# A change to a kernel

A Trainium2 kernel in Tile. Each change is traced through the code before it is run; then its result is given, and at the end why.

## The inputs

From the reference program:

~~~python
kernel_name = 'mk_adj_resnorm_d2_adj_512_b29884'
def setup_inputs(seed: int = 0):
    np.random.seed(seed)
    _w = jnp.asarray
    def _rec_inputs():
        import jax
        import jax.numpy as jnp
        _gk = jax.random.key(seed)
        x = -0.0005207 + 1.001 * jax.random.normal(jax.random.fold_in(_gk, 1), (4096, 512), jnp.float32)
        _a = jax.random.bernoulli(jax.random.fold_in(_gk, 2), 0.0078125, (4096, 4096))
        _af = _a.astype(jnp.float32)
        adj = _af
        return x, adj
    x, adj = _rec_inputs()
    def _L0_gnn_setup():
        import jax, jax.numpy as jnp
        import numpy as np
        N = 4096
        IN = 512
        D = 128
        H = 4
        SLOPE = 0.2
        NEG = -1e+30
        key = jax.random.key(seed)
        ks = jax.random.split(key, 8)
        stdv = 1.0 / np.sqrt(H * D)
        inputs = jax.random.normal(ks[0], (N, IN), jnp.float32)
        adjacency = jax.random.randint(ks[1], (N, N), 0, 2).astype(jnp.float32)
        weight = jax.random.uniform(ks[2], (IN, H * D), jnp.float32, -stdv, stdv)
        weight_u = jax.random.uniform(ks[3], (H, D, 1), jnp.float32, -1.0, 1.0)
        weight_v = jax.random.uniform(ks[4], (H, D, 1), jnp.float32, -1.0, 1.0)
        bias = jax.random.uniform(ks[5], (1, H * D), jnp.float32, -stdv, stdv)
        proj_w = jax.random.normal(ks[6], (IN, H * D), jnp.float32) * 0.02
        proj_b = jnp.zeros((H * D,), jnp.float32)
        return {'inputs': inputs, 'adjacency': adjacency, 'weight': weight, 'weight_u': weight_u, 'weight_v': weight_v, 'bias': bias, 'proj_w': proj_w, 'proj_b': proj_b}
    _L0_gnn_all = _L0_gnn_setup()
    _L0_gnn_in = {k: v for k, v in _L0_gnn_all.items() if k in ('weight', 'weight_u', 'weight_v', 'bias', 'proj_w', 'proj_b', )}
    del _L0_gnn_all
    def _L1_gnn_setup():
        import jax, jax.numpy as jnp
        import numpy as np
        N = 4096
        INPUT_DIM = 512
        KEY_DIM = 64
        OUT_DIM = 512
        N_HEADS = 8
        IDENTITY_BIAS = 0.01
        MASK_VAL = 1e+16
        def _xavier(key, shape, gain=np.sqrt(2.0)):
            std = gain * np.sqrt(2.0 / (shape[-2] + shape[-1]))
            return jax.random.normal(key, shape, dtype=jnp.float32) * np.float32(std)
        key = jax.random.key(seed)
        kx, ka, kk, kq, kv, ko = jax.random.split(key, 6)
        node_matrix = jax.random.normal(kx, (N, INPUT_DIM), dtype=jnp.float32)
        adjacency_matrix = jax.random.bernoulli(ka, 0.01, (N, N)).astype(jnp.float32)
        Wks = _xavier(kk, (N_HEADS, INPUT_DIM, KEY_DIM))
        Wqs = _xavier(kq, (N_HEADS, INPUT_DIM, KEY_DIM))
        Wvs = _xavier(kv, (N_HEADS, INPUT_DIM, KEY_DIM))
        Wo = _xavier(ko, (N_HEADS, KEY_DIM, OUT_DIM))
        return {'node_matrix': node_matrix, 'adjacency_matrix': adjacency_matrix, 'Wks': Wks, 'Wqs': Wqs, 'Wvs': Wvs, 'Wo': Wo}
    _L1_gnn_all = _L1_gnn_setup()
    _L1_gnn_in = {k: v for k, v in _L1_gnn_all.items() if k in ('Wks', 'Wqs', 'Wvs', 'Wo', )}
    del _L1_gnn_all
    return {
        "x": x,
        "adj": adj,
        "L0_gnn_weight": _L0_gnn_in["weight"],
        "L0_gnn_weight_u": _L0_gnn_in["weight_u"],
        "L0_gnn_weight_v": _L0_gnn_in["weight_v"],
        "L0_gnn_bias": _L0_gnn_in["bias"],
        "L0_gnn_proj_w": _L0_gnn_in["proj_w"],
        "L0_gnn_proj_b": _L0_gnn_in["proj_b"],
        "L1_gnn_Wks": _L1_gnn_in["Wks"],
        "L1_gnn_Wqs": _L1_gnn_in["Wqs"],
        "L1_gnn_Wvs": _L1_gnn_in["Wvs"],
        "L1_gnn_Wo": _L1_gnn_in["Wo"],
    }
~~~

## The kernel

This version passes the check below. Parts that the changes do not touch are left out, as marked.

~~~python
from contextlib import ExitStack
import concourse.bass as bass
import concourse.tile as tile
from concourse import mybir
from concourse.masks import make_identity
from concourse._compat import with_exitstack
F32 = mybir.dt.float32
BF16 = mybir.dt.bfloat16
I32 = mybir.dt.int32
F8 = mybir.dt.float8e4
AF = mybir.ActivationFunctionType
ALU = mybir.AluOpType
AX = mybir.AxisListType
DRAM = bass.MemoryType.DRAM
PSUM = bass.MemoryType.PSUM
P = 128
EPS = 1e-5
NEG = -1e30
SLOPE = 0.2
MASK_VAL = 1e16
IDENTITY_BIAS = 0.01
LOWEST = -3.0e38
F_MAX = 40.0
SUM_MIN = 1e-20
SUM_MAX = 1e30
class Later:
    def __init__(self):
        self.n = 0
        self.todo = []
    def at(self, steps, fn):
        self.todo.append((self.n + steps, fn))
    def step(self):
        self.n += 1
        due = [fn for n, fn in self.todo if n <= self.n]
        self.todo = [(n, fn) for n, fn in self.todo if n > self.n]
        for fn in due:
            fn()
    def flush(self):
        while self.todo:
            self.step()
# ... lines 41 to 57 left out
):
    nc = tc.nc
    N, D = x.shape
    H0, D0, _ = weight_u.shape
    H1, _, KD = wks.shape
    NT = N // P
    NG = NT // 4
    KC = D // P
    PW = 1024
    NP = N // PW
    BT = PW // P
    LA = 6
    HP = P // KD
    const = ctx.enter_context(tc.tile_pool(name="gconst", bufs=1))
    small = ctx.enter_context(tc.tile_pool(name="gsmall", bufs=3))
    dram = ctx.enter_context(tc.tile_pool(name="gdram", bufs=1, space=DRAM))
    ident = const.tile([P, P], F32, name="ident")
    make_identity(nc, ident)
    minus_half = const.tile([P, 1], F32, name="minus_half")
    nc.gpsimd.memset(minus_half, -0.5)
    base_d = [dram.tile([P, D], F32, name=f"base_d{i}") for i in range(NT)]
    x1_d = [dram.tile([P, D], F32, name=f"x1_d{i}") for i in range(NT)]
    q_d = [dram.tile([P, KC, 4, P], F32, name=f"q_d{g}") for g in range(NG)]
    def rows(src, g):
        return src[g * 4 * P:(g + 1) * 4 * P, :].rearrange("(t p) d -> p t d", p=P)
    def on_all_partitions(src, n):
        return bass.AP(tensor=src.tensor, offset=src.offset, ap=[[0, P], [1, n]])
    def layernorm(dst, y):
        st = small.tile([P, 6], F32, name="bn_st")
        nc.vector.bn_stats(st, y)
        mv = small.tile([P, 2], F32, name="bn_mv")
        nc.vector.bn_aggr(mv, st)
        ve = small.tile([P, 1], F32, name="bn_ve")
        nc.gpsimd.tensor_scalar(ve, mv[:, 1:2], EPS, None, op0=ALU.add)
        rs = small.tile([P, 1], F32, name="bn_rs")
        nc.gpsimd.tensor_tensor(rs, ve, minus_half, op=ALU.pow)
        nc.vector.tensor_scalar(dst, y, mv[:, 0:1], rs, op0=ALU.subtract, op1=ALU.mult)
    def transpose_group(dst, src, psum, tag):
        for c in range(KC):
            p = psum.tile([P, 4, P], F32, name=tag)
            for t in range(4):
                nc.tensor.transpose(p[:, t, :], src[:, t, c * P:(c + 1) * P], ident)
            if c % 2:
                nc.vector.tensor_copy(dst[:, c, :], p.rearrange("p t r -> p (t r)"))
            else:
                nc.scalar.activation(dst[:, c, :], p.rearrange("p t r -> p (t r)"), AF.Copy)
    def attention(heads, width, values, front, finish, ring, work, psum, copy_engine):
        pending = []
        state = {}
        def drain():
            if pending:
                pending.pop(0)()
        def products(i, h, c, k, pt):
            def go():
                o = state[i]["o"]
                for b in range(4):
                    j = c * BT + k * 4 + b
                    nc.tensor.matmul(o[:, h * width:(h + 1) * width], pt[:, b, :],
                                     values[:, j, h * width:(h + 1) * width],
                                     start=(j == 0), stop=(j == NT - 1))
                if h == heads - 1 and j == NT - 1:
                    s = state.pop(i)
                    finish(i, s["o"], s["nm"], s["sums"])
            return go
        def back(i, h, c):
            s = state[i]
            if h == 0 and c == 0:
                s["o"] = psum.tile([P, heads * width], F32, name="o_ps", bufs=1)
# ... lines 126 to 128 left out
            for k in range(BT // 4):
                p = psum.tile([P, 4, P], F32, name="t_ps", bufs=2)
# ... lines 131 to 133 left out
                pt = work.tile([P, 4, P], F32, name="pt", bufs=3)
# ... lines 135 to 141 left out
        for n in range(len(steps) + LA):
            if n < len(steps):
                i, h, c = steps[n]
                if h == 0 and c == 0:
                    state[i] = {
                        "nm": small.tile([P, heads], F32, name="nm"),
                        "sums": small.tile([P, heads, NP], F32, name="sums"),
                    }
                if c == 0:
                    mx = small.tile([P, NP], F32, name="mx")
                z = ring.tile([P, PW], F32, name="z")
# ... lines 153 to 161 left out
    def one_over_sums(sums, heads):
        total = small.tile([P, heads], F32, name="total")
        nc.vector.tensor_reduce(total, sums, AX.X, ALU.add)
        rinv = small.tile([P, heads], F32, name="rinv")
        nc.vector.reciprocal(rinv, total)
        return rinv
    with tc.tile_pool(name="l0", bufs=1) as l0:
        support = l0.tile([P, NT, D], F32, name="support")
        f1_b = l0.tile([P, H0, N], F32, name="f1_b")
        f2 = l0.tile([P, NT, H0], F32, name="f2")
        with tc.tile_pool(name="l0s", bufs=2) as sp, \
                tc.tile_pool(name="l0sp", bufs=2, space=PSUM) as ps:
            w_sb = sp.tile([P, KC, D], F32, name="w_sb", bufs=1)
            pw_sb = sp.tile([P, KC, D], F32, name="pw_sb", bufs=1)
            uv = sp.tile([P, 2, D], F32, name="uv", bufs=1)
            bb = sp.tile([P, 2, D], F32, name="bb", bufs=1)
            xs = {}
            def load_x(g):
                xs[g] = sp.tile([P, 4, D], F32, name="x_sb")
                nc.sync.dma_start(xs[g], rows(x, g))
# ... lines 182 to 189 left out
            for g in range(NG):
# ... lines 191 to 193 left out
                xT = sp.tile([P, KC, 4 * P], F32, name="xT")
                transpose_group(xT, xg, ps, "t_ps")
                f1 = sp.tile([P, 4, H0], F32, name="f1")
                for t in range(4):
                    i = 4 * g + t
                    s_ps = ps.tile([P, D], F32, name="s_ps")
# ... lines 200 to 202 left out
                    b_ps = ps.tile([P, D], F32, name="b_ps")
# ... lines 204 to 207 left out
                    for k, f in ((0, f1[:, t, :]), (1, f2[:, i, :])):
                        prod = sp.tile([P, H0, D0], F32, name="prod")
# ... lines 210 to 212 left out
                    base = sp.tile([P, D], F32, name="base")
# ... lines 214 to 216 left out
                for h in range(H0):
                    p = ps.tile([P, 4, P], F32, name="f_ps")
# ... lines 219 to 223 left out
        with tc.tile_pool(name="l0w", bufs=2) as wp, \
                tc.tile_pool(name="l0r", bufs=LA + 2) as ring, \
                tc.tile_pool(name="l0p", bufs=1, space=PSUM) as ps:
            adjs = {}
            bases = {}
            def load_adj(i, c):
                adjs[i, c] = wp.tile([P, PW], F32, name="adj_sb", bufs=NP + 1)
                nc.sync.dma_start(adjs[i, c], adj[i * P:(i + 1) * P, c * PW:(c + 1) * PW])
            def front0(i, h, c, z, m):
                if i == 0 and h == 0:
                    load_adj(0, c)
                if h == 1 and c == 0:
                    bases[i] = wp.tile([P, D], F32, name="y0")
# ... lines 237 to 242 left out
                pen = wp.tile([P, PW], F32, name="pen")
# ... lines 244 to 249 left out
            def finish0(i, o, nm, sums):
                rinv = one_over_sums(sums, H0)
                nc.vector.scalar_tensor_tensor(rinv, nm, -NEG, rinv, op0=ALU.not_equal,
                                               op1=ALU.mult)
                agg = wp.tile([P, H0, D0], F32, name="agg", bufs=1)
                nc.vector.tensor_mul(agg, o.rearrange("p (h d) -> p h d", h=H0),
                                     rinv[:, :, None].to_broadcast([P, H0, D0]))
                y = bases.pop(i)
                nc.vector.tensor_add(y, y, agg.rearrange("p h d -> p (h d)"))
                layernorm(y, y)
                nc.sync.dma_start(x1_d[i], y)
            attention(H0, D0, support, front0, finish0, ring, wp, ps, lambda k: "scalar")
    with tc.tile_pool(name="l1", bufs=1) as l1:
        kT = l1.tile([P, KC, N], F32, name="kT")
        v = l1.tile([P, NT, D], F32, name="v")
        wo_sb = l1.tile([P, KC, D], F32, name="wo_sb")
        nc.scalar.dma_start(wo_sb, wo.rearrange("(c a) k e -> (a k) c e", a=HP))
        with tc.tile_pool(name="l1s", bufs=2) as sp, \
                tc.tile_pool(name="l1sp", bufs=2, space=PSUM) as ps:
            w3 = {}
            for name, src in (("wk", wks), ("wv", wvs), ("wq", wqs)):
                w3[name] = sp.tile([P, KC, H1, KD], F32, name=name, bufs=1)
# ... lines 272 to 276 left out
            def load_x1(g):
                x1s[g] = sp.tile([P, 4, D], F32, name="x1_sb")
                for t in range(4):
                    nc.sync.dma_start(x1s[g][:, t, :], x1_d[4 * g + t])
            load_x1(0)
            for g in range(NG):
                if g + 1 < NG:
                    load_x1(g + 1)
                xT = sp.tile([P, KC, 4 * P], F32, name="x1T", bufs=1)
                transpose_group(xT, x1s.pop(g), ps, "t_ps")
                qg = sp.tile([P, KC, 4 * P], F32, name="q_sb", bufs=1)
                for m in range(KC):
                    k_ps = ps.tile([P, 4 * P], F32, name="k_ps")
# ... lines 290 to 293 left out
                    q_ps = ps.tile([P, 4 * P], F32, name="q_ps")
# ... lines 295 to 299 left out
                for t in range(4):
                    v_ps = ps.tile([P, D], F32, name="v_ps")
# ... lines 302 to 305 left out
        with tc.tile_pool(name="l1w", bufs=2) as wp, \
                tc.tile_pool(name="l1r", bufs=LA + 2) as ring, \
                tc.tile_pool(name="l1p", bufs=1, space=PSUM) as ps:
# ... lines 309 to 311 left out
            def load_q(i):
                qs[i] = wp.tile([P, KC, P], F32, name="qT")
                nc.sync.dma_start(qs[i], q_d[i // 4][:, :, i % 4, :])
            def load_pen(i, c):
                a = wp.tile([P, PW], F32, name="pen_sb", bufs=NP + 1)
                nc.sync.dma_start(a, adj[i * P:(i + 1) * P, c * PW:(c + 1) * PW])
                d = i * P - c * PW
                diag = 0 <= d < PW
                if diag:
                    nc.vector.tensor_tensor(a[:, d:d + P], a[:, d:d + P], ident, op=ALU.max)
                nc.gpsimd.tensor_scalar(a, a, -1.0, MASK_VAL, op0=ALU.add, op1=ALU.mult)
                if diag:
                    nc.vector.scalar_tensor_tensor(a[:, d:d + P], ident, IDENTITY_BIAS,
                                                   a[:, d:d + P], op0=ALU.mult, op1=ALU.add)
                pens[i, c] = a
            def front1(i, h, c, z, m):
# ... lines 328 to 331 left out
                if h == 1 and c == 0:
                    x1t[i] = wp.tile([P, D], F32, name="y1")
# ... lines 334 to 337 left out
                s_ps = ps.tile([P, PW], F32, name="s_ps", bufs=2)
# ... lines 339 to 348 left out
            def finish1(i, o, nm, sums):
                rinv = one_over_sums(sums, H1)
                o_sb = wp.tile([P, H1, KD], F32, name="o_sb", bufs=1)
# ... lines 352 to 354 left out
                t_ps = ps.tile([P, KC, P], F32, name="m_ps")
                for c in range(KC):
                    nc.tensor.transpose(t_ps[:, c, :], flat[:, c * P:(c + 1) * P], ident)
                oT = wp.tile([P, KC, P], F32, name="oT", bufs=1)
                nc.vector.tensor_copy(oT, t_ps)
                y_ps = ps.tile([P, D], F32, name="m_ps")
# ... lines 361 to 386 left out
):
    nc = tc.nc
    N, D = x.shape
    H0, D0, _ = weight_u.shape
    H1, _, KD = wks.shape
    NT = N // P
    G = 512
    NG = N // G
    GT = G // P
    KC = D // P
    HP = P // KD
    NP1 = H1 // HP
    CH = 8
    NCH = NT // CH
    W0 = D0 + 1
    W = 1024
    NW = N // W
    WT = W // P
    CJ = 4
    NCJ = NT // CJ
    BK = 3
    MS = 64
    MA = 32
    ctx.enter_context(tc.manual_schedule())
    main = ctx.enter_context(ExitStack())
    const = main.enter_context(tc.tile_pool(name="const", bufs=1))
    small = main.enter_context(tc.tile_pool(name="small", bufs=6))
    dram = main.enter_context(tc.tile_pool(name="dram", bufs=1, space=DRAM))
    ident = const.tile([P, P], F32, name="ident")
    make_identity(nc, ident)
    minus_half = const.tile([P, 1], F32, name="minus_half")
    nc.gpsimd.memset(minus_half, -0.5)
    ones = const.tile([P, KD], F32, name="ones")
    nc.gpsimd.memset(ones, 1.0)
    ident_e = const.tile([P, P], F32, name="ident_e")
    nc.vector.tensor_scalar(ident_e, ident, 1.0100501670841679, None, op0=ALU.mult)
    most = const.tile([P, NG * NP1], F32, name="most")
    total = const.tile([P, NG * NP1], F32, name="total")
    base_d = [dram.tile([P, D], F32, name=f"base_d{i}") for i in range(NT)]
    x1_d = [dram.tile([P, D], F32, name=f"x1_d{i}") for i in range(NT)]
    sup_d = [dram.tile([P, NT, W0], F32, name=f"sup_d{h}") for h in range(H0)]
    fr_d = [dram.tile([2, H0, W], F32, name=f"fr_d{w}") for w in range(NW)]
    adj_d = [[dram.tile([W, CJ * P], BF16, name=f"adj_d{w}_{c}") for c in range(NCJ)]
             for w in range(NW)]
    x1T_d = [dram.tile([P, KC, G], F32, name=f"x1T_d{g}") for g in range(NG)]
    k_d = [[dram.tile([P, 2, G], F32, name=f"k_d{m}_{c}") for c in range(NCH)]
           for m in range(NP1)]
    v_d = [[dram.tile([P, CH, P], F32, name=f"v_d{m}_{c}") for c in range(NCH)]
           for m in range(NP1)]
    q_d = [[dram.tile([P, G], F32, name=f"q_d{m}_{g}") for g in range(NG)]
           for m in range(NP1)]
    def on_all_partitions(src, n):
        return bass.AP(tensor=src.tensor, offset=src.offset, ap=[[0, P], [1, n]])
    def normal_factors(y):
        st = small.tile([P, 6], F32, name="bn_st")
        nc.vector.bn_stats(st, y)
        mv = small.tile([P, 2], F32, name="bn_mv")
        nc.vector.bn_aggr(mv, st)
        ve = small.tile([P, 1], F32, name="bn_ve")
        nc.gpsimd.tensor_scalar(ve, mv[:, 1:2], EPS, None, op0=ALU.add)
        rs = small.tile([P, 1], F32, name="bn_rs")
        nc.gpsimd.tensor_tensor(rs, ve, minus_half, op=ALU.pow)
        nb = small.tile([P, 1], F32, name="bn_nb")
# ... lines 450 to 452 left out
    def wait_by_tile(name, bufs, **kw):
        return tc.tile_pool(name=name, bufs=bufs, reuse_waits="tile", **kw)
    span = const.tile([P, NG, 4], F32, name="span")
    right = main.enter_context(ExitStack())
    xp = right.enter_context(tc.tile_pool(name="xp", bufs=2, space=PSUM, side="right"))
    later = Later()
    with tc.tile_pool(name="l0", bufs=NG) as l0, \
            tc.tile_pool(name="l0t", bufs=NCJ) as adjT_p, \
            tc.tile_pool(name="l0w", bufs=2) as wp, \
            tc.tile_pool(name="op", bufs=6, space=PSUM) as op:
        LA = 3
# ... lines 464 to 468 left out
        def narrow(w, c):
            if w:
                token = small.tile([P, 1], F32, name="token")
                nc.vector.memset(token, 0.0)
                seen = small.tile([P, 1], F32, name="seen")
                nc.gpsimd.tensor_copy(seen, token)
            nc.gpsimd.dma_start(adj_d[w][c],
                                adj[w * W:(w + 1) * W, c * CJ * P:(c + 1) * CJ * P])
        def turn_in0(w, c):
            stage[w, c] = adjT_p.tile([P, CJ, W], BF16, name="stage", bufs=2)
            nc.sync.dma_start_transpose(stage[w, c], adj_d[w][c])
        def shrink(w, c, k):
            if k == 0:
                adjT[w, c] = pools[w % 2][0].tile([P, CJ, W], F8, name="adjT", bufs=NCJ)
            nc.scalar.activation(adjT[w, c][:, k, :], stage[w, c][:, k, :], AF.Copy,
                                 saturate=False)
        def values(n, g):
            sup[n, g] = pools[n % 2][1].tile([P, GT, W0], F32, name="sup_t", bufs=NG)
            return sup[n, g]
        def load_fr(w, h):
            fr_t[w, h] = wp.tile([P, 2, W], F32, name="fr_t")
            src = fr_d[w]
            nc.sync.dma_start(
                fr_t[w, h],
                bass.AP(tensor=src.tensor, offset=src.offset + h * W,
                        ap=[[0, P], [H0 * W, 2], [1, W]]))
        def front(w, h, j):
            fr = fr_t[w, h]
            if j % 2 == 0:
                z = wp.tile([P, 2, W], F8, name="z")
# ... lines 499 to 502 left out
                az = wp.tile([P, 2, W], F8, name="az")
# ... lines 504 to 507 left out
            p = wp.tile([P, W], F32, name="p", bufs=LA + 1)
# ... lines 509 to 512 left out
        with tc.tile_pool(name="l0s", bufs=2) as sp:
            w_sb = [sp.tile([P, D], F32, name=f"w_sb{c}", bufs=1) for c in range(KC)]
            pw_sb = [sp.tile([P, D], F32, name=f"pw_sb{c}", bufs=1) for c in range(KC)]
            uv = sp.tile([P, 2, D], F32, name="uv", bufs=1)
            bb = sp.tile([P, 2, D], F32, name="bb", bufs=1)
            xs = {}
            def load_x(g):
                for t in range(GT):
                    i = g * GT + t
                    xs[i] = sp.tile([P, D], F32, name="x_sb", bufs=3 * GT)
                    nc.sync.dma_start(xs[i], x[i * P:(i + 1) * P, :])
# ... lines 524 to 533 left out
            def factors(g, s4):
                t0, t1 = g * GT, (g + 1) * GT
                a = sp.tile([P, GT, H0], F32, name="aj")
                nc.scalar.activation(a, fs[g][:, 0], AF.Exp)
                dj[g] = l0.tile([P, GT, H0], F32, name="dj")
                nc.scalar.activation(dj[g], fs[g][:, 0], AF.Exp, scale=SLOPE - 1.0)
                fr = sp.tile([P, 2, H0, GT], F32, name="fr")
# ... lines 541 to 555 left out
                def rest():
                    p = op.tile([P, G], F32, name="o_ps")[0:2 * H0 * GT, 0:P]
                    nc.tensor.transpose(p, fr.rearrange("p k h t -> p (k h t)"), ident)
                    row = sp.tile([2 * H0 * GT, P], F32, name="fr_row")
                    nc.vector.tensor_copy(row, p)
                    r0 = g * G % W
                    nc.sync.dma_start(
                        fr_d[g * G // W][:, :, r0:r0 + G].rearrange(
                            "k h (t r) -> (k h) t r", r=P), row)
# ... lines 565 to 572 left out
            beside.setdefault(NT - 2, []).append(lambda: [front(*u) for u in steps[0:LA]])
            xTs = {}
            def turn_x(g, c):
                if c == 0:
                    xTs[g] = sp.tile([P, KC, G], F32, name="xT")
                p = xp.tile([P, GT, P], F32, name="x_ps")
                for t in range(GT):
                    nc.tensor.transpose(p[:, t, :], xs[g * GT + t][:, c * P:(c + 1) * P], ident)
                dst = xTs[g][:, c, :]
                if c % 2:
                    nc.vector.tensor_copy(dst, p.rearrange("p t r -> p (t r)"))
                else:
                    nc.scalar.activation(dst, p.rearrange("p t r -> p (t r)"), AF.Copy)
            for c in range(KC):
                turn_x(0, c)
            for g in range(NG):
                xg = [xs[g * GT + t] for t in range(GT)]
                xT = xTs.pop(g)
                if g == 0:
                    nc.gpsimd.tensor_add(bb[:, 0, :], bb[:, 0, :], bb[:, 1, :])
                for t in range(GT):
                    nc.gpsimd.tensor_tensor(xg[t], xg[t], bb[:, 0, :], op=ALU.add)
                fs[g] = l0.tile([P, 2, GT, H0], F32, name="f")
                s4 = sp.tile([P, GT, H0, W0], F32, name="s4")
                for t in range(GT):
                    i = g * GT + t
                    if t == 1 and g + 2 < NG:
                        load_x(g + 2)
                    for fn in beside.get(i, []):
                        fn()
                    s_ps = op.tile([P, G], F32, name="o_ps")
                    for c in range(KC):
                        nc.tensor.matmul(s_ps, xT[:, c, t * P:(t + 1) * P], w_sb[c],
                                         start=(c == 0), stop=(c == KC - 1))
                    if g + 1 < NG:
                        turn_x(g + 1, t)
                    b_ps = op.tile([P, G], F32, name="o_ps")
                    for c in range(KC):
                        nc.tensor.matmul(b_ps, xT[:, c, t * P:(t + 1) * P], pw_sb[c],
                                         start=(c == 0), stop=(c == KC - 1))
                    nc.scalar.activation(s4[:, t, :, 0:D0],
                                         s_ps.rearrange("p (h d) -> p h d", h=H0), AF.Copy)
                    for k in range(2):
                        prod = sp.tile([P, H0, D0], F32, name="prod")
# ... lines 617 to 620 left out
                    base = sp.tile([P, D], F32, name="base", bufs=4)
                    nc.vector.tensor_tensor(base, b_ps, xg[t], op=ALU.add)
                    nc.sync.dma_start(base_d[i], base)
                    later.step()
                factors(g, s4)
            later.flush()
        turn_p = right.enter_context(wait_by_tile("turn", 2, side="right"))
        wk = turn_p.tile([P, KC, H1, KD], F32, name="wk", bufs=1)
        xTs = {}
        def load_w(dst, src, c):
            nc.sync.dma_start(dst[:, c], src[:, c * P:(c + 1) * P, :].rearrange("h p k -> p h k"))
        def load_xT(g):
            xTs[g] = turn_p.tile([P, KC, G], F32, name="xT1")
            nc.sync.dma_start(xTs[g], x1T_d[g])
        with wait_by_tile("l0v", 2) as vp:
            pools[1] = vp, vp
            def beside_unit(w, h, j):
                n = w * H0 + h
                if j == 2 * LA and n + 1 < len(passes):
                    w1, h1 = passes[n + 1]
                    load_fr(w1, h1)
                    for g in range(NG):
                        nc.sync.dma_start(values(n + 1, g), sup_d[h1][:, g * GT:(g + 1) * GT, :])
                u = h * NT + j
                if w + 1 < NW:
                    for c in range(NCJ):
                        if u == 20 + 10 * c:
# ... lines 648 to 650 left out
                        for k in range(CJ):
                            if u == 58 + 9 * c + 4 * k // 3:
                                shrink(w + 1, c, k)
                elif u % 4 == 0 and NT <= u < NT + 4 * KC:
                    load_w(wk, wks, (u - NT) // 4)
                elif h == H0 - 1 and j in (NT // 2, NT // 2 + CJ):
                    load_xT((j - NT // 2) // CJ)
            def finish(w, h, o):
                if h == 0:
                    agg_t[w] = turn_p.tile([P, WT, H0, D0], F32, name="agg", bufs=1)
                rinv = {}
                def invert(k):
                    width = min(BK, WT - k * BK)
                    den = small.tile([P, BK], F32, name="den")
                    nc.vector.tensor_scalar(den[:, 0:width], o[k][:, 0:width, D0], 1e-30, None,
                                            op0=ALU.max)
                    rinv[k] = small.tile([P, BK], F32, name="rinv")
                    nc.vector.reciprocal(rinv[k][:, 0:width], den[:, 0:width])
                def divide(t):
                    k, b = t // BK, t % BK
                    nc.scalar.activation(agg_t[w][:, t, h, :], o[k][:, b, 0:D0], AF.Copy,
                                         scale=rinv[k][:, b:b + 1])
                for k in range(len(o)):
                    later.at(2, lambda k=k: invert(k))
                for t in range(WT):
                    later.at(4 + t, lambda t=t: divide(t))
                    if h == H0 - 1:
                        later.at(5 + t, lambda t=t: add_base(w, t))
                        later.at(12 + 3 * t // 2, lambda t=t: close(w, t))
            def add_base(w, t):
                nc.gpsimd.dma_start(agg_t[w][:, t].rearrange("p h d -> p (h d)"),
                                    base_d[w * WT + t], accum_op=ALU.add)
            def close(w, t):
                i = w * WT + t
                y = agg_t[w][:, t].rearrange("p h d -> p (h d)")
                rs, nb = normal_factors(y)
                def normalise():
                    nc.scalar.activation(y, y, AF.Identity, bias=nb, scale=rs)
                    nc.sync.dma_start(x1_d[i], y)
                later.at(6, normalise)
                later.at(8 if w + 1 < NW else 11, lambda: turn(y, i))
            def turn(y, i):
                p = xp.tile([P, KC, P], F32, name="x_ps")
                for c in range(KC):
                    nc.tensor.transpose(p[:, c, :], y[:, c * P:(c + 1) * P], ident)
                later.at(2, lambda: turned(p, i))
            def turned(p, i):
                x1T = turn_p.tile([P, KC, P], F32, name="x1T", bufs=4)
                nc.scalar.activation(x1T, p, AF.Copy)
                nc.sync.dma_start(x1T_d[i // GT][:, :, i % GT * P:(i % GT + 1) * P], x1T)
            for n, (w, h, j) in enumerate(steps):
# ... lines 702 to 704 left out
                if j == 0:
                    o_t[w, h] = [op.tile([P, G], F32, name="o_ps")[:, 0:BK * W0].rearrange(
# ... lines 707 to 714 left out
                if j == NT - 1:
                    finish(w, h, o_t.pop((w, h)))
                later.step()
            for _ in range(4 + WT):
                later.step()
    with wait_by_tile("l1", 1) as l1, wait_by_tile("l1a", 2) as lp, \
            wait_by_tile("l1p", 3, space=PSUM) as ps:
        wo_sb = l1.tile([P, KC, D], F32, name="wo_sb")
        nc.scalar.dma_start(wo_sb, wo.rearrange("(c a) k e -> (a k) c e", a=HP))
        kt, vt, qt, at, mdt, pt, q_sum, o_t, o_sb, a_sum, on_t = ({} for _ in range(11))
        def turn_in(dst, g, j0):
            r = g * G % W
            nc.sync.dma_start_transpose(dst, adj_d[g * G // W][j0 // CJ][r:r + G, :])
        def load_adjT(g, c):
            at[g, c] = lp.tile([P, CH, G], BF16, name="adjT1", bufs=NCH + 2)
            for n in range(0, CH, CJ):
                turn_in(at[g, c][:, n:n + CJ, :], g, c * CH + n)
        def load_md(g):
            mdb = lp.tile([P, GT, G], BF16, name="mdb", bufs=1)
            turn_in(mdb, g, g * GT)
            mdt[g] = lp.tile([P, GT, G], F32, name="md")
            nc.gpsimd.dma_start(mdt[g], mdb)
        def finish_md(g):
            for t in range(GT):
                d = mdt[g][:, t, t * P:(t + 1) * P]
                nc.vector.tensor_tensor(d, d, ident_e, op=ALU.max)
        def load_kv(g, m, c):
            kt[g, m, c] = lp.tile([P, 2 * G], F32, name="k_sb", bufs=3)
            nc.sync.dma_start(kt[g, m, c], k_d[m][c].rearrange("p a r -> p (a r)"))
            vt[g, m, c] = lp.tile([P, CH, P], F32, name="v_sb", bufs=3)
            nc.sync.dma_start(vt[g, m, c], v_d[m][c])
        def load_q(g, m):
            qt[g, m] = lp.tile([P, G], F32, name="q_sb")
            nc.sync.dma_start(qt[g, m], q_d[m][g])
        with wait_by_tile("l1s", 2) as sp:
            wq = sp.tile([P, KC, H1, KD], F32, name="wq", bufs=1)
            wv = sp.tile([P, KC, H1, KD], F32, name="wv", bufs=1)
# ... lines 752 to 755 left out
            def keys_or_queries(g, w, dst):
                for m in range(0, NP1, 2):
                    s = ps.tile([P, HP, G], F32, name="s_ps")
                    for n in range(2):
                        for c in range(KC):
                            nc.tensor.matmul(s[:, n, :], w[:, c, (m + n) * P:(m + n + 1) * P],
                                             xTs[g][:, c, :], start=(c == 0), stop=(c == KC - 1))
                    kq = sp.tile([P, HP, G], F32, name="kq")
                    if w is wk:
                        nc.vector.tensor_copy(kq, s)
                    else:
                        nc.scalar.activation(kq, s, AF.Copy, scale=float(KD) ** -0.5)
                    for n in range(2):
                        nc.sync.dma_start(dst[m + n][g // 2][:, g % 2, :] if w is wk
                                          else dst[m + n][g], kq[:, n, :])
                    later.step()
                    later.step()
            def all_values(g):
                vg = sp.tile([P, GT, D], F32, name="vg")
                for t in range(0, GT, 2):
                    v2 = ps.tile([P, HP, G], F32, name="s_ps")
                    for n in range(2):
                        for c in range(KC):
                            nc.tensor.matmul(v2[:, n, :],
                                             xTs[g][:, c, (t + n) * P:(t + n + 1) * P],
                                             wv[:, c, :], start=(c == 0), stop=(c == KC - 1))
                    nc.scalar.activation(vg[:, t, :], v2[:, 0, :], AF.Copy)
                    nc.vector.tensor_copy(vg[:, t + 1, :], v2[:, 1, :])
                    later.step()
                    later.step()
                for m in range(NP1):
                    nc.sync.dma_start(v_d[m][g // 2][:, g % 2 * GT:(g % 2 + 1) * GT, :],
                                      vg[:, :, m * P:(m + 1) * P])
            keys_or_queries(0, wk, k_d)
            keys_or_queries(1, wk, k_d)
            for g in range(NG):
                if g and g + 1 < NG:
                    load_xT(g + 1)
                if g == NG - 3:
                    load_md(0)
                    load_adjT(0, 0)
                    load_q(0, 0)
                    load_kv(0, 0, 0)
                if g == NG - 2:
                    for c in range(1, NCH):
                        load_adjT(0, c)
                if g == NG - 1:
                    finish_md(0)
                if g > 1:
                    keys_or_queries(g, wk, k_d)
                keys_or_queries(g, wq, q_d)
                all_values(g)
                xTs.pop(g)
            later.flush()
        right.close()
        with wait_by_tile("l1w", 2) as wp, wait_by_tile("l1o", 1, space=PSUM) as op:
            NB = 3
            later = Later()
            pairs = [(g, m) for g in range(NG) for m in range(NP1)]
            units = [(g, m, j) for g, m in pairs for j in range(NT)]
            index = {u: n for n, u in enumerate(units)}
            def loads(u):
                n = index[u]
                g, m, j = u
                if j % CH == 0:
                    if n + CH < len(units):
                        g1, m1, j1 = units[n + CH]
                        if j1 == 0:
                            load_q(g1, m1)
                        load_kv(g1, m1, j1 // CH)
                    if m == NP1 - 1 and g + 1 < NG:
                        load_adjT(g + 1, j // CH)
                if m == 1 and j == 0 and g + 1 < NG:
                    load_md(g + 1)
                if m == 2 and j == 0 and g + 1 < NG:
                    finish_md(g + 1)
            def scores(g, m, j):
                loads((g, m, j))
                s = ps.tile([P, HP, G], F32, name="s_ps")
                a = j % CH * P
                k = kt[g, m, j // CH]
                for c in range(0, P, MS):
                    for e in range(HP):
                        r = slice(e * KD, (e + 1) * KD)
                        nc.tensor.matmul(s[c:c + MS, e, :], k[r, a + c:a + c + MS],
                                         qt[g, m][r, :], start=True, stop=True)
                return s
            def both_heads(j):
                return j % 2 == 0 and j % 16 != 14
            def weigh(g, m, j, s):
                nc.scalar.activation(s, s, AF.Exp)
                p = wp.tile([P, HP, G], F32, name="p1", bufs=10)
                if j // GT == g:
                    mask = mdt[g][:, j % GT, None, :]
                else:
                    mask = at[g, j // CH][:, j % CH, None, :]
                nc.vector.tensor_tensor(p, s, mask.to_broadcast([P, HP, G]), op=ALU.mult)
                pt[g, m, j] = p
            def add_up(g, m, j):
                if j < 2:
                    return
                p = pt[g, m, j]
                if j == 2:
                    q_sum[g, m] = wp.tile([P, HP, G], F32, name="q_sum")
                    q = q_sum[g, m]
                    nc.gpsimd.tensor_tensor(q, pt[g, m, 0], p, op=ALU.add)
                    nc.gpsimd.tensor_tensor(q[:, 1, :], q[:, 1, :], pt[g, m, 1][:, 1, :],
                                            op=ALU.add)
                    return
                q = q_sum[g, m]
                if both_heads(j):
                    nc.gpsimd.tensor_tensor(q, q, p, op=ALU.add)
                    return
                nc.gpsimd.tensor_tensor(q[:, 1, :], q[:, 1, :], p[:, 1, :], op=ALU.add)
                if j == 3:
                    a_sum[g, m] = op.tile([P, G], F32, name="a_ps")
                    nc.vector.tensor_tensor(a_sum[g, m], pt[g, m, 1][:, 0, :], p[:, 0, :],
                                            op=ALU.add)
                else:
                    a = a_sum[g, m]
                    nc.vector.tensor_tensor(a, a, p[:, 0, :], op=ALU.add)
                if j == NT - 1:
                    part = wp.tile([P, G], F32, name="a_sb")
# ... lines 879 to 881 left out
            def products(g, m, j):
                if j == 0:
                    o_t[g, m] = op.tile([P, G], F32, name="o1_ps")
                o = o_t[g, m]
                p = pt[g, m, j]
                v = vt[g, m, j // CH]
                for c in range(0, P, MA):
                    r = slice(c, c + MA)
                    nc.tensor.matmul(o[r, :], v[:, j % CH, r], p[:, c // KD, :],
                                     start=(j == 0), stop=(j == NT - 1))
            def all_sums(g, m, s):
                q = q_sum.pop((g, m))
                for c in range(0, P, MA):
                    nc.tensor.matmul(s[c:c + MA, :], ones[:, 0:MA], q[:, c // KD, :],
                                     start=True, stop=True)
            def divide(g, m, s):
                if m == 0:
                    on_t[g] = wp.tile([P, NP1, G], F32, name="on")
                n = index[g, m, 0] // NT
                den = wp.tile([P, G], F32, name="den1")
                nc.scalar.activation(den, s, AF.Copy, accum_out=total[:, n:n + 1])
                r = wp.tile([P, G], F32, name="r1")
                def invert(t):
                    a = slice(t * P, (t + 1) * P)
                    nc.vector.reciprocal(r[:, a], den[:, a])
                def rest():
                    nc.scalar.activation(den, r, AF.Copy, accum_out=most[:, n:n + 1])
                    nc.gpsimd.tensor_tensor(on_t[g][:, m, :], o_sb.pop((g, m)), r, op=ALU.mult)
                for t in range(GT):
                    later.at(1 + t, lambda t=t: invert(t))
                later.at(GT + 2, rest)
            def divide_at_once(g, m, s):
                n = index[g, m, 0] // NT
                r = wp.tile([P, G], F32, name="r1")
                o = o_sb.pop((g, m))
                for t in range(GT):
                    a = slice(t * P, (t + 1) * P)
                    nc.vector.reciprocal(r[:, a], s[:, a])
                    nc.vector.tensor_tensor(on_t[g][:, m, a], o[:, a], r[:, a], op=ALU.mult)
                for src, sums in ((s, total), (r, most)):
                    den = wp.tile([P, G], F32, name="den1")
                    nc.scalar.activation(den, src, AF.Copy, accum_out=sums[:, n:n + 1])
            def project(g, t, s, ms=range(NP1)):
                for m in ms:
                    nc.tensor.matmul(s, on_t[g][:, m, t * P:(t + 1) * P], wo_sb[:, m, :],
                                     start=(m == 0), stop=(m == NP1 - 1))
            def close1(g, t, s):
                i = g * GT + t
                y = wp.tile([P, D], F32, name="y1", bufs=4)
                nc.sync.dma_start(y, x1_d[i])
                nc.vector.tensor_tensor(y, y, s, op=ALU.add)
                rs, nb = normal_factors(y)
                def normalise():
                    nc.scalar.activation(y, y, AF.Identity, bias=nb, scale=rs)
                    nc.sync.dma_start(out[i * P:(i + 1) * P, :], y)
                later.at(6, normalise)
# ... lines 938 to 940 left out
            last_pair = [list(range(a, b)) for a, b in zip(ends, ends[1:])]
            tiles = [(g, t) for g in range(NG) for t in range(GT)]
            last = []
            def step(batch, extra_sum, extra_tile):
                got = [scores(*u) for u in batch]
                if extra_sum or extra_tile:
                    extra = ps.tile([P, HP, G], F32, name="s_ps")
                if extra_sum:
                    all_sums(*extra_sum, extra[:, 0, :])
                if extra_tile:
                    project(*extra_tile, extra[:, 1, :])
                for u, su in zip(batch, got):
                    weigh(*u, su)
                if extra_tile:
                    close1(*extra_tile, extra[:, 1, :])
                if extra_sum:
                    divide(*extra_sum, extra[:, 0, :])
                for u in batch:
                    add_up(*u)
                for g, m, j in last:
                    products(g, m, j)
                for g, m, j in last:
                    if j == NT - 1:
                        o_sb[g, m] = wp.tile([P, G], F32, name="o_sb")
                        nc.scalar.activation(o_sb[g, m], o_t.pop((g, m)), AF.Copy)
                last[:] = batch
                later.step()
            for n, (g, m) in enumerate(pairs):
                for js in per_pair if n + 1 < len(pairs) else last_pair:
                    whole = len(js) == NB
                    step([(g, m, j) for j in js],
                         None if whole or n < 1 else pairs[n - 1],
                         None if whole or n < NP1 + 1 else tiles[n - NP1 - 1])
            step([], None, None)
            step([], None, tiles[-5])
            for _ in range(4):
                later.step()
            den_ps = ps.tile([P, HP, G], F32, name="s_ps")[:, 0, :]
            all_sums(*pairs[-1], den_ps)
            y_ps = [op.tile([P, G], F32, name=name) for name in ("o1_ps", "a_ps")]
            for n in range(2):
                project(*tiles[n - 4], y_ps[n], range(NP1 - 1))
            divide_at_once(*pairs[-1], den_ps)
            for n in range(2):
                project(*tiles[n - 4], y_ps[n], [NP1 - 1])
                close1(*tiles[n - 4], y_ps[n])
                later.step()
            for t in tiles[-2:]:
                step([], None, t)
            later.flush()
    with tc.tile_pool(name="fin", bufs=1) as fin, \
            tc.tile_pool(name="finp", bufs=1, space=PSUM) as ps:
        ok = fin.tile([P, 8], F32, name="ok")
        ends = fin.tile([P, 6], F32, name="ends")
# ... lines 995 to 999 left out
        for n, (value, limit, op) in enumerate((
                (ends[:, 2:3], F_MAX, ALU.is_le), (ends[:, 3:4], F_MAX, ALU.is_le),
                (ends[:, 4:5], -F_MAX, ALU.is_ge), (ends[:, 5:6], -F_MAX, ALU.is_ge),
                (ends[:, 0:1], SUM_MAX, ALU.is_le), (ends[:, 1:2], 1.0 / SUM_MIN, ALU.is_le))):
            nc.vector.tensor_scalar(ok[:, n:n + 1], value, limit, None, op0=op)
        all_ok = fin.tile([P, 1], F32, name="all_ok")
        nc.vector.tensor_reduce(all_ok, ok[:, 0:6], AX.X, ALU.min)
        count = ps.tile([1, 1], F32, name="count")
        nc.tensor.matmul(count, all_ok, ones[:, 0:1], start=True, stop=True)
        count_i = fin.tile([1, 1], I32, name="count_i")
        nc.vector.tensor_copy(count_i, count)
# ... lines 1011 to 1015 left out
_INS = ['x', 'adj', 'L0_gnn_weight', 'L0_gnn_weight_u', 'L0_gnn_weight_v', 'L0_gnn_bias',
        'L0_gnn_proj_w', 'L0_gnn_proj_b', 'L1_gnn_Wks', 'L1_gnn_Wqs', 'L1_gnn_Wvs', 'L1_gnn_Wo']
_OUTS = [((4096, 512), 'float32')]
def kernel(**inputs):
# ... lines 1020 to 1026 left out
    for name in _INS:
        a = _np.ascontiguousarray(inputs[name])
        arrays[f"in_{name}_dram"] = a
        args.append(nc.dram_tensor(f"in_{name}_dram", a.shape, _mybir.dt.from_np(a.dtype), kind="ExternalInput").ap())
    for i, (shape, dtype) in enumerate(_OUTS):
        dt = _mybir.dt.from_np(_np.dtype(dtype))
        args.append(nc.dram_tensor(f"out_{i}_dram", shape, dt, kind="ExternalOutput").ap())
# ... lines 1034 to 1039 left out
~~~

## The check

Each version is built for the chip and then run in the instruction-level simulator with its race detector on. The run must end, and the outputs must be finite and agree with the reference within bounds. A version can fail by a data race, a semaphore race, a deadlock, NaN or inf, wrong values, a read of memory that it has not written, or a refusal by the build. The simulator fills memory that was never written with NaN and refuses most reads of bytes that still belong to an earlier tile. Tile gives a tile its slot at its first write; tiles of one tag take their slots in the order in which the code first writes them, while other ready work may be reordered; a deadlock over slots is found when the kernel is built.

## Change 1, to the kernel above

~~~diff
--- before.py
+++ after.py
@@ -604,12 +604,14 @@
                     for c in range(KC):
                         nc.tensor.matmul(s_ps, xT[:, c, t * P:(t + 1) * P], w_sb[c],
                                          start=(c == 0), stop=(c == KC - 1))
-                    if g + 1 < NG:
+                    if g + 1 < NG and t == GT - 1:
                         turn_x(g + 1, t)
                     b_ps = op.tile([P, G], F32, name="o_ps")
                     for c in range(KC):
                         nc.tensor.matmul(b_ps, xT[:, c, t * P:(t + 1) * P], pw_sb[c],
                                          start=(c == 0), stop=(c == KC - 1))
+                    if g + 1 < NG and t < GT - 1:
+                        turn_x(g + 1, t)
                     nc.scalar.activation(s4[:, t, :, 0:D0],
                                          s_ps.rearrange("p (h d) -> p h d", h=H0), AF.Copy)
                     for k in range(2):
@@ -644,7 +646,7 @@
                 u = h * NT + j
                 if w + 1 < NW:
                     for c in range(NCJ):
-                        if u == 20 + 10 * c:
+                        if u == 16 + 8 * c:
                             narrow(w + 1, c)
                         if u == 44 + 9 * c:
                             turn_in0(w + 1, c)
@@ -746,6 +748,17 @@
         def load_q(g, m):
             qt[g, m] = lp.tile([P, G], F32, name="q_sb")
             nc.sync.dma_start(qt[g, m], q_d[m][g])
+        def score(g, m, j):
+            s = ps.tile([P, HP, G], F32, name="s_ps")
+            a = j % CH * P
+            k = kt[g, m, j // CH]
+            for c in range(0, P, MS):
+                for e in range(HP):
+                    r = slice(e * KD, (e + 1) * KD)
+                    nc.tensor.matmul(s[c:c + MS, e, :], k[r, a + c:a + c + MS],
+                                     qt[g, m][r, :], start=True, stop=True)
+            return s
+        first = {}
         with wait_by_tile("l1s", 2) as sp:
             wq = sp.tile([P, KC, H1, KD], F32, name="wq", bufs=1)
             wv = sp.tile([P, KC, H1, KD], F32, name="wv", bufs=1)
@@ -773,14 +786,25 @@
             def all_values(g):
                 vg = sp.tile([P, GT, D], F32, name="vg")
                 for t in range(0, GT, 2):
-                    v2 = ps.tile([P, HP, G], F32, name="s_ps")
+                    at_end = g == NG - 1 and t == GT - 2
+                    if at_end:
+                        for n in range(3):
+                            first[n] = score(0, 0, n)
+                            nc.scalar.activation(first[n], first[n], AF.Exp)
+                        v2 = [xp.tile([P, GT, P], F32, name="x_ps").rearrange("p t r -> p (t r)")
+                              for _ in range(2)]
+                    else:
+                        v2 = ps.tile([P, HP, G], F32, name="s_ps")
+                        v2 = [v2[:, n, :] for n in range(2)]
                     for n in range(2):
                         for c in range(KC):
-                            nc.tensor.matmul(v2[:, n, :],
-                                             xTs[g][:, c, (t + n) * P:(t + n + 1) * P],
+                            nc.tensor.matmul(v2[n], xTs[g][:, c, (t + n) * P:(t + n + 1) * P],
                                              wv[:, c, :], start=(c == 0), stop=(c == KC - 1))
-                    nc.scalar.activation(vg[:, t, :], v2[:, 0, :], AF.Copy)
-                    nc.vector.tensor_copy(vg[:, t + 1, :], v2[:, 1, :])
+                    nc.scalar.activation(vg[:, t, :], v2[0], AF.Copy)
+                    if at_end:
+                        nc.scalar.activation(vg[:, t + 1, :], v2[1], AF.Copy)
+                    else:
+                        nc.vector.tensor_copy(vg[:, t + 1, :], v2[1])
                     later.step()
                     later.step()
                 for m in range(NP1):
@@ -831,19 +855,12 @@
                     finish_md(g + 1)
             def scores(g, m, j):
                 loads((g, m, j))
-                s = ps.tile([P, HP, G], F32, name="s_ps")
-                a = j % CH * P
-                k = kt[g, m, j // CH]
-                for c in range(0, P, MS):
-                    for e in range(HP):
-                        r = slice(e * KD, (e + 1) * KD)
-                        nc.tensor.matmul(s[c:c + MS, e, :], k[r, a + c:a + c + MS],
-                                         qt[g, m][r, :], start=True, stop=True)
-                return s
+                return first[index[g, m, j]] if index[g, m, j] in first else score(g, m, j)
             def both_heads(j):
                 return j % 2 == 0 and j % 16 != 14
             def weigh(g, m, j, s):
-                nc.scalar.activation(s, s, AF.Exp)
+                if index[g, m, j] not in first:
+                    nc.scalar.activation(s, s, AF.Exp)
                 p = wp.tile([P, HP, G], F32, name="p1", bufs=10)
                 if j // GT == g:
                     mask = mdt[g][:, j % GT, None, :]
@@ -925,7 +942,7 @@
                 for m in ms:
                     nc.tensor.matmul(s, on_t[g][:, m, t * P:(t + 1) * P], wo_sb[:, m, :],
                                      start=(m == 0), stop=(m == NP1 - 1))
-            def close1(g, t, s):
+            def close1(g, t, s, wait=6):
                 i = g * GT + t
                 y = wp.tile([P, D], F32, name="y1", bufs=4)
                 nc.sync.dma_start(y, x1_d[i])
@@ -934,14 +951,14 @@
                 def normalise():
                     nc.scalar.activation(y, y, AF.Identity, bias=nb, scale=rs)
                     nc.sync.dma_start(out[i * P:(i + 1) * P, :], y)
-                later.at(6, normalise)
+                later.at(wait, normalise)
             per_pair = [list(range(j, min(j + NB, NT))) for j in range(0, NT, NB)]
             n_short = 6
             ends = [NB * n - (n > n_short) for n in range(len(per_pair) + 1)]
             last_pair = [list(range(a, b)) for a, b in zip(ends, ends[1:])]
             tiles = [(g, t) for g in range(NG) for t in range(GT)]
             last = []
-            def step(batch, extra_sum, extra_tile):
+            def step(batch, extra_sum, extra_tile, wait=6):
                 got = [scores(*u) for u in batch]
                 if extra_sum or extra_tile:
                     extra = ps.tile([P, HP, G], F32, name="s_ps")
@@ -952,7 +969,7 @@
                 for u, su in zip(batch, got):
                     weigh(*u, su)
                 if extra_tile:
-                    close1(*extra_tile, extra[:, 1, :])
+                    close1(*extra_tile, extra[:, 1, :], wait)
                 if extra_sum:
                     divide(*extra_sum, extra[:, 0, :])
                 for u in batch:
@@ -972,9 +989,9 @@
                          None if whole or n < 1 else pairs[n - 1],
                          None if whole or n < NP1 + 1 else tiles[n - NP1 - 1])
             step([], None, None)
-            step([], None, tiles[-5])
-            for _ in range(4):
+            for _ in range(3):
                 later.step()
+            step([], None, tiles[-5], 2)
             den_ps = ps.tile([P, HP, G], F32, name="s_ps")[:, 0, :]
             all_sums(*pairs[-1], den_ps)
             y_ps = [op.tile([P, G], F32, name=name) for name in ("o1_ps", "a_ps")]
@@ -983,10 +1000,10 @@
             divide_at_once(*pairs[-1], den_ps)
             for n in range(2):
                 project(*tiles[n - 4], y_ps[n], [NP1 - 1])
-                close1(*tiles[n - 4], y_ps[n])
+                close1(*tiles[n - 4], y_ps[n], 2)
                 later.step()
             for t in tiles[-2:]:
-                step([], None, t)
+                step([], None, t, 2)
             later.flush()
     with tc.tile_pool(name="fin", bufs=1) as fin, \
             tc.tile_pool(name="finp", bufs=1, space=PSUM) as ps:
~~~

### Trace

**Step 1. The hunks in order.**
- Group loop of layer 0: `turn_x(g + 1, t)` moves behind the `b_ps` matmuls for t = 0..2 and stays between `s_ps` and `b_ps` for t = 3. Tags `x_ps` (2 slots), `o_ps` (6), `xT` (2).
- `narrow(w + 1, c)` runs at u = 16 + 8c, not 20 + 10c. DRAM tiles `adj_d`, tags `token`, `seen`.
- New `score` and dict `first`: tag `s_ps`, reads of `kt`, `qt`.
- `all_values`: at g = 7, t = 2, three scores and their Exp are made early; the last two value tiles go to `x_ps` in `xp`, and both copies run on ScalarE.
- `scores` and `weigh` use `first` for indices 0, 1, 2.
- `close1` and `step` take `wait`; the three `later.step()` calls now precede the step for `tiles[-5]`, and tail tiles normalise after 2.

**Step 2. Moved transposes: can an operand be missing?** With NG = 8 and GT = KC = 4, group 0 gets its transposes from `for c in range(KC): turn_x(0, c)`. In group g the calls still come at t = 0, 1, 2, 3, so `if c == 0: xTs[g] = sp.tile(...)` comes first and chunk 3 is emitted before group g + 1 does `xTs.pop(g)`. The source `xs[(g + 1) * GT + t]` gets its bias, `nc.gpsimd.tensor_tensor(xg[t], xg[t], bb[:, 0, :])`, only when group g + 1 begins, after all four transposes in code order. No stale or altered read.

**Step 3. Moved transposes: a slot cycle?** ScalarE (c even) or VectorE (c odd) now meets the copy of `x_ps` after PE has done `b_ps` of tile i. Could `b_ps` wait on that same engine's later work? `o_ps` has six slots and a tile takes two, with an occasional one from `rest`, so `b_ps` of tile i needs a slot from about two or three tiles earlier. Its reader (s4 copy, `base`, or the `row` copy of `rest`) is ahead of the copy on its queue. `x_ps` slot t needs the copy of t − 2, which is also ahead. At t = 3 the old order holds. Every wait points backwards in code order.

**Step 4. `narrow` earlier.** NCJ = 8, so c = 0, 3, 7 give u = 16, 40, 72, against `turn_in0` at 44, 71, 107. The writer of `adj_d[w + 1][c]` always precedes its reader in the code. Each `adj_d[w][c]` is its own DRAM tile, so there is no earlier reader to clobber. These are plain casting copies from gpsimd, legal there, and no second transposing stream arises. The conditions at the left-out part of `beside_unit` are shown in the diff context itself. Nothing else depends on the number.

**Step 5. Early scores: are the operands written?** `load_q(0, 0)` and `load_kv(0, 0, 0)` run at g = NG − 3 = 5. They read `q_d[0][0]`, stored by `keys_or_queries(0, wq, q_d)` in group 0, and `k_d[0][0]`, stored by the key calls for groups 0 and 1. `score(0, 0, n)` at g = 7 uses a = 0, 128, 256 of a 1024-column `k_sb`, up to column 384. `k_sb` has three slots and no other load is made before the main loop, so nothing rotates them away. The names `kt`, `qt`, `ps`, `MS` exist at that point; `index` is used only in functions called after its definition.

**Step 6. `s_ps` slots.** A tile is 2·512·4 = 4096 bytes, two banks; three slots are six banks. At g = 7 the queries take two tiles and values t = 0 takes one, all with their copies emitted before the scores. Then scores 0, 1, 2 fill all three slots. Does anything ask for a fourth before `weigh` reads them? The following `v2` is in `xp`, it is the last trip of `range(0, 4, 2)`, and g = 7 is the last group. In the main loop n = 0 and js = [0, 1, 2], `whole` is true and the extra is None, so no `s_ps` is made in that step; `score(0, 0, 3)` comes after the three `weigh` reads. The slots free in order.

**Step 7. `xp` use.** `xp` is closed by `right.close()`, after `all_values(7)`, so it is open. Shape [P, 4, 128] fp32 is 2048 bytes, one bank, and the same size as `[P, KC, P]`. Two tiles, two slots. Could pending `turn` work compete? The longest chain from the last `finish` is about 22 + 11 + 2 = 35 steps; 12 are run at the end of layer 0, and groups 0 to 6 supply over 80. None is left, and `later` gets no new entries there. A 512-column matmul fits one bank. `v2 = [v2[:, n, :] for n in range(2)]` evaluates the old tile before rebinding.

**Step 8. Banks taken over by `l1o`.** After `right.close()`, `o1_ps` and `a_ps` use the two banks beside `l1p`, which `xp` held. The new last readers are the two ScalarE copies into `vg`. The first writes are PE products in the second step and VectorE's `a_sum` at j = 3. Is there an order? `op` comes from `wait_by_tile`, which waits for the earlier tile; `l1p` itself already overlays the plain `op` pool of layer 0 that way. The waited copies precede on ScalarE and depend only on PE work emitted before; no cycle. The Trainium skill says two engines must not touch one PSUM bank and quadrant together; the three scores lie in different bank pairs, and each Exp depends on its own matmuls.

**Step 9. Exactly one Exp.** `first[n]` is exponentiated in `all_values`, and `weigh` skips keys found in `first`. Keys are 0, 1, 2, and `index` gives those only to (0, 0, 0..2). `loads` still runs inside `scores`, so `load_kv(0, 0, 1)` is issued at j = 0. Values are unchanged. `p1` overlaying the closed `l1s` memory waits on `vg` stores, which wait on copies that no main-loop work blocks.

**Step 10. Tail.** `ends` gives 0, 3, ..., 18, 20, 23, 26, 29, 32, so in the last pair batch 6 is short and sums `pairs[30]`. Its `rest` at GT + 2 = 6 falls at the ends of batches 6 to 10 and `step([], None, None)`: six exactly. So `on_t[7][:, 2]` is written before `project(..., range(NP1 - 1))`. The empty step also writes `o_sb[7, 3]` before `divide_at_once`. `tiles[-5]` = (6, 3) needs `on_t[6]`, finished many steps before. Moving it later loses nothing.

**Step 11. `wait=2`.** Tile 27 counts one at its own step's end and normalises at the `later.step()` in trip n = 0; 28 at n = 1; 29 and 30 in the last two steps; 31 in `flush`. At most two are pending, below `y1`'s four slots and `small`'s six. `rs`, `nb` and `y` are bound per call, and their writers precede the normalise in code. `den_ps` and two later extras fit three `s_ps` slots, since `divide_at_once` reads `den_ps` before them. All of tiles 27 to 31 are closed once.

**Step 12. Weighing.** Riskiest is the trio of scores occupying every `s_ps` slot across the phase boundary, closed by the value tiles in `xp` and by `scores` returning `first` in the first whole batch. Next is the handover of `xp` banks, closed by the per-tile wait of `l1o`. `normal_factors` and `add_up` are partly unseen but untouched here. No fault follows; the forecast is a pass.

Verdict before the run: it passes the check (chance of passing: 88 in 100).

### Result

The version passed the check. It also gave the right result on a Trainium2 chip.

## Why change 1 passed

A near version deadlocked:

~~~text
DeadlockException: Deadlock detected!
Tile y1_26144 (needed by I-26145, InstDMACopy from kernel.py::948) is waiting for a slot of tag 'y1' (without tag= or offset=, a tile's tag is its name) of pool 'l1w' (bufs=4); all of that tag's slots are held by y1_26050, y1_26091, y1_26106, y1_26125.
If the tiles on a line above must be live at the same time, raise bufs= for their tag or give some of them another tag.
  line 1051, in kernel: with _tile.TileContext(nc) as tc:
~~~

From that version to this one:

~~~diff
--- before.py
+++ after.py
@@ -943,5 +943,5 @@
                     nc.tensor.matmul(s, on_t[g][:, m, t * P:(t + 1) * P], wo_sb[:, m, :],
                                      start=(m == 0), stop=(m == NP1 - 1))
-            def close1(g, t, s):
+            def close1(g, t, s, wait=6):
                 i = g * GT + t
                 y = wp.tile([P, D], F32, name="y1", bufs=4)
@@ -952,5 +952,5 @@
                     nc.scalar.activation(y, y, AF.Identity, bias=nb, scale=rs)
                     nc.sync.dma_start(out[i * P:(i + 1) * P, :], y)
-                later.at(6, normalise)
+                later.at(wait, normalise)
             per_pair = [list(range(j, min(j + NB, NT))) for j in range(0, NT, NB)]
             n_short = 6
@@ -959,5 +959,5 @@
             tiles = [(g, t) for g in range(NG) for t in range(GT)]
             last = []
-            def step(batch, extra_sum, extra_tile):
+            def step(batch, extra_sum, extra_tile, wait=6):
                 got = [scores(*u) for u in batch]
                 if extra_sum or extra_tile:
@@ -970,5 +970,5 @@
                     weigh(*u, su)
                 if extra_tile:
-                    close1(*extra_tile, extra[:, 1, :])
+                    close1(*extra_tile, extra[:, 1, :], wait)
                 if extra_sum:
                     divide(*extra_sum, extra[:, 0, :])
@@ -992,5 +992,5 @@
             for _ in range(3):
                 later.step()
-            step([], None, tiles[-5])
+            step([], None, tiles[-5], 2)
             den_ps = ps.tile([P, HP, G], F32, name="s_ps")[:, 0, :]
             all_sums(*pairs[-1], den_ps)
@@ -1001,8 +1001,8 @@
             for n in range(2):
                 project(*tiles[n - 4], y_ps[n], [NP1 - 1])
-                close1(*tiles[n - 4], y_ps[n])
+                close1(*tiles[n - 4], y_ps[n], 2)
                 later.step()
             for t in tiles[-2:]:
-                step([], None, t)
+                step([], None, t, 2)
             later.flush()
     with tc.tile_pool(name="fin", bufs=1) as fin, \
~~~

The tail could most easily have broken at tag `y1`, which has `bufs=4`. `close1` takes a slot with `nc.sync.dma_start(y, x1_d[i])`; the slot is free only after `normalise`, which `later` emits some steps on.

In the near version the three `later.step()` calls already preceded `step([], None, tiles[-5])`, but the delay was still 6. Tile 27 then counts its own step, two in the `for n in range(2)` loop and tile 30's step: four. When tile 31's load is emitted, tiles 27 to 30 hold all four slots, and the first `normalise` stands later in the code, under `tc.manual_schedule()`. The message says this: `y1_26144`, needed by an `InstDMACopy`, waits while four `y1` tiles hold the slots. That they are tiles 27 to 30 follows from the count; it does not name them.

With `later.at(wait, normalise)` and `wait` 2, tile 27 finishes in trip n = 0, 28 in n = 1, 29 in tile 30's step and 30 in tile 31's; at most two are live.

The kernel before the change kept 6 safely: four steps followed tile 27's own, so it closed in trip n = 0 and tiles 28 to 31 just filled four slots. The rule, slots held until last use, comes from the message and code.

The trace in hindsight. Step 11 decided it: its count of when tiles 27 to 31 normalise recounts correctly, and "At most two are pending, below `y1`'s four slots" is the property the near version lacked. Step 10 is also right that `rest` falls on the sixth step. Step 12 ranked the `s_ps` trio and the `xp` banks above `y1`; the near run shows `y1` had broken one edit earlier. The pass settles the doubts over the `s_ps` slots, the bank handover and the earlier `narrow` for this build and run. Steps 4 and 10 use lines that the listing leaves out but the diff prints; the left-out lines of `normal_factors` and `add_up`, named in step 12, are printed nowhere, and that step rests only on the change not touching them. Step 9's placing of `p1` over the closed `l1s` memory is a guess.

To carry over. When a change moves deferred steps ahead of the work that allocates tiles, recount for each tile how many steps run before its last use, and compare the most tiles live at once with that tag's `bufs`.
